# A change to a kernel

A Trainium2 kernel in raw Bass. Each change is traced through the code before it is run; then its result is given, and at the end why.

## The inputs

From the reference program:

~~~python
kernel_name = 'mk_gnn_preln_d2_gnn_r64_76b543'
~~~

The reference program's inputs, by name, type and shape:

~~~text
x: float32 [50000, 256]
src: int32 [12500]
dst: int32 [12500]
edge_attr_16: float32 [12500, 16]
edge_attr_4: float32 [12500, 4]
L0_gnn_W: float32 [256, 256]
L0_gnn_b: float32 [256]
L1_gnn_W_up0: float32 [64, 64]
L1_gnn_W_up1: float32 [64, 64]
L1_gnn_M1: float32 [16, 64]
L1_gnn_M2: float32 [64, 64]
L1_gnn_M3: float32 [64, 64]
L1_gnn_M4: float32 [64, 256]
L1_gnn_W_lin0: float32 [64, 64]
L1_gnn_W_lin1: float32 [64, 64]
L1_gnn_Wsc0: float32 [64, 64]
L1_gnn_Wsc1: float32 [64, 64]
L1_gnn_Wc0: float32 [64, 5]
L1_gnn_Wc1: float32 [64, 4]
L1_gnn_WB0: float32 [64, 64]
L1_gnn_WB1: float32 [64, 64]
L1_gnn_gamma0: float32 [64]
L1_gnn_beta0: float32 [64]
L1_gnn_gamma1: float32 [64]
~~~

## The kernel

This version passes the check below. Parts that the changes do not touch are left out, as marked.

~~~python
from contextlib import ExitStack
import concourse.bass as bass
from concourse import mybir
ALU = mybir.AluOpType
ACT = mybir.ActivationFunctionType
F32 = mybir.dt.float32
BF16 = mybir.dt.bfloat16
F16 = mybir.dt.float16
I32 = mybir.dt.int32
P = 128
N = 50000
E = 12500
D = 256
C = 64
R = 16
J = 4
# ... lines 17 to 20 left out
T = -(-E // P)
T += T % 2
S = T // 2
# ... lines 24 to 26 left out
EDGES = P * T
EPS = 1e-5
INV3 = 3.0 ** -0.5
# ... lines 30 to 35 stand in the diff
        self.b, self.u, self.k, self.n, self.unroll, self.looped = b, u, k, n, unroll, looped
    def at(self, d=0):
        return self.b * self.unroll + (self.u - d)
    def live(self, d=0):
        assert not self.looped or self.k >= d, "more steps have to come before the loop"
        return 0 <= self.k - d < self.n
    def slot(self, d, m):
        return (self.u - d) % m
    def even(self, d):
        return (self.u - d) % 2 == 0
    def half(self, d):
# ... lines 47 to 54 stand in the diff
        for u in range(unroll):
            body(Step(b, u, first * unroll + u, n, unroll, looped=True))
    for s in range(hi * unroll, n + skew):
        body(Step(s // unroll, s % unroll, s, n, unroll))
def run_written_out(n, skew, body):
    for s in range(n + skew):
        body(Step(s // 4, s % 4, s, n, 4))
def run_groups(eng, skew, body):
    run(eng, G, skew, body, first=1, unroll=XS)
class Signal:
    def __init__(self, sem, base=0):
        self.sem, self.base = sem, base
def done(eng, sem, s, d=0, per=1):
    if s.live(d):
        eng.wait_ge(sem.sem, s.at(d) * per + (per + sem.base))
def landed(eng, slots, s, d=0, dmas=1):
    if s.live(d):
        one = slots[s.slot(d, len(slots))]
        eng.wait_ge(one.sem, s.uses(d, len(slots)) * (16 * dmas) + one.base)
def all_landed(eng, slots, n, dmas=1):
    for i, one in enumerate(slots):
        eng.wait_ge(one.sem, 16 * dmas * len(range(i, n, len(slots))) + one.base)
def reused(slots, n, count):
    return [Signal(one.sem, one.base + 16 * len(range(i, n, len(slots)))) for i, one in enumerate(slots)][:count]
class Chain:
    def __init__(self, eng, sem, per=0, i=0, marked=0):
        self.eng, self.sem, self.base, self.per, self.k = eng, sem.sem, i * per + sem.base, per, marked
# ... lines 82 to 84 left out
    def wait(self):
        self.eng.wait_ge(self.sem, self.base + self.k)
# ... lines 87 to 91 left out
def build(nc, x, src, dst, ea16, ea4, W, b, Wup0, Wup1, M1, M2, M3, M4, Wlin0, Wlin1, Wsc0, Wsc1,
          Wc0, Wc1, WB0, WB1, gamma0, beta0, gamma1, out):
    with ExitStack() as ctx:
        def sb(name, shape, dt=F32):
            return ctx.enter_context(nc.sbuf_tensor(name, shape, dt))
        def sem(name):
            return ctx.enter_context(nc.semaphore(name))
        def sems(name, n):
            return [Signal(sem(f"{name}{i}")) for i in range(n)]
# ... lines 101 to 104 left out
        def dram(name, shape, dt=F32):
            return nc.dram_tensor(name, shape, dt, kind="Internal").ap()
        x1_tab = dram("x1_tab", [N + 2 * P, D])
# ... lines 108 to 114 stand in the diff
        ident = sb("ident", [P, P])
        later = sb("later", [P, 2, 2 * P])
        ones = sb("ones", [P, P])
# ... lines 118 to 139 left out
        m_sb = sb("m_sb", [P, 3, P])
        m4_sb = sb("m4_sb", [P, 4 * C])
# ... lines 142 to 145 left out
        src_c = sb("src_c", [P, T])
# ... lines 147 to 157 left out
        ea16_sb = sb("ea16_sb", [P, T * R])
        ea4_sb = sb("ea4_sb", [P, T, 4])
        deg = sb("deg", [P, G * J])
        of_node = sb("of_node", [P, G * J, 2])
        dinv2 = sb("dinv2", [P, G * J])
# ... lines 163 to 169 stand in the diff
        hb = sb("hb", [P, 2, J, D])
        ht = sb("ht", [P, 4, 4 * P])
        x1b = sb("x1b", [P, 2, J * D])
# ... lines 173 to 186 left out
        difference = x1b[:, 0, 0:4 * P].rearrange("p (a e) -> p a e", a=2)
# ... lines 188 to 212 left out
        bias = sb("bias", [P, C])
        bank = [ctx.enter_context(nc.psum_tensor(f"bank{i}", [P, 512], F32)) for i in range(8)]
# ... lines 215 to 220 stand in the diff
        def xj(t, slot, width):
            return t[:, slot, 0:J * width].rearrange("p (j d) -> p j d", j=J)
        def by_component(rows):
            return rows.rearrange("p (c x) -> p x c", x=3)
# ... lines 225 to 235 left out
        edge_loads, loads, mlp_loads = [], [], []
# ... lines 237 to 248 left out
        for to, w0, w1 in ((up_w, Wup0, Wup1), (lin_w, Wlin0, Wlin1), (sc_w, Wsc0, Wsc1)):
            loads += [(to[0:C, 0, 0:C], w0), (to[C:P, 0, C:P], w1), (to[0:C, 1, 0:C], w1), (to[C:P, 1, C:P], w1)]
# ... lines 251 to 258 stand in the diff
        loads += [(g_b[:, i, :], w.partition_broadcast(P)) for i, w in enumerate((gamma0, beta0, gamma1))]
        LOADED, MLP_LOADED = 16 * len(loads), 16 * len(mlp_loads)
        EDGES_LOADED = 16 * len(edge_loads)
        CLEARED = 16 * (S + 2)
        pre = named("pre", "dve_chain consts edges mlp inputs prepared b3 claim_cleared cleared deg root dinv dinv_out")
        cnt = named("cnt", "rbf onehot counted turned0 act0 layer1 act1 layer2 act2 layer3 act3 layer4 weights")
        tpw_out = sems("tpw_out", 2)
        p1 = named("p1", "chain_a chain_b chain_m chain_n stats1 root1 norm1 relu1 turned ht xw x1 stats2 root2 norm2 "
                         "relu2 gram")
        x_in, x1_out, claim_out, node_in, win_in = (sems("x_in", XS), sems("x1_out", 2), sems("claim_out", 1), sems("node_in", 1),
                                                   sems("win_in", 1))
        e1 = named("e1", "own others chain_a chain_b chain_c eq sidx coef stats root norm relu turned ht xw v "
                         "merged add")
        e1_got, e1_out = sems("e1_got", 4), sems("e1_out", 1)
        odd = {n: Signal(p1[n].sem, S * per) for n, per in (("chain_m", 1), ("chain_n", 2), ("stats2", 1), ("root2", 1),
# ... lines 274 to 280 stand in the diff
        fs = named("fs", "chain grams grams_end products z sums var root weights")
        p2 = named("p2", "biased chain_a chain_b stats root norm relu turned ht y out")
        used = reused(x_in, G, XS)
        odd_in = used[:4]
        y_in, y_out = reused(odd_in, S, 4) + used[4:], sems("y_out", 2)
        f = named("f", "chain rows")
        f_in, f_out = reused(y_in, G, 4), sems("f_out", 4)
        for chain, per in (("chain_a", 1), ("chain_b", 1), ("chain_c", 3)):
            e2[chain] = Signal(e1[chain].sem, S * per)
            if chain != "chain_c":
                e3[chain] = Signal(e1[chain].sem, 2 * S * per)
        n_consts = []
        waited = {nc.gpsimd.engine: sem("waited_pool"), nc.tensor.engine: sem("waited_pe"),
                  nc.vector.engine: sem("waited_dve")}
        def settle(eng):
            eng.sem_inc(waited[eng.engine], 1)
        def x1_landed(eng):
            for slot in range(2):
                eng.wait_ge(x1_out[slot].sem, 16 * (slot + 1) * S)
        block = ctx.enter_context(nc.Block())
        @block.gpsimd
        def _(pool):
            g = nc.gpsimd
            n = [0]
            def const(instruction, wait=False):
                n[0] += 1
                instruction.then_inc(pre["consts"].sem, 1)
                if wait:
                    pool.wait_ge(pre["consts"].sem, n[0])
            const(g.memset(ident[:], 0.0), wait=True)
# ... lines 311 to 314 left out
            const(g.memset(later[:, 1, P:2 * P], 1.0), wait=True)
# ... lines 316 to 320 left out
            const(g.memset(node_ok[:], 1.0), wait=True)
# ... lines 322 to 324 left out
            const(g.affine_select(out=v, in_=v, compare_op=ALU.is_gt, fill=0.0, base=N, pattern=[[-NG, G], [-1, J]],
                                  channel_multiplier=-J))
            const(g.iota(iota_h[:], pattern=[[1, G * J]], base=0, channel_multiplier=0,
                         allow_small_or_imprecise_dtypes=True))
# ... lines 329 to 336 stand in the diff
            for t in (ones[:], ones_bf[:], h2b[:, :, :, 0:1], h2[:, :, :, 0:1]):
# ... lines 338 to 354 stand in the diff
            def claim_step(s):
                t = s.k
                if t == 0:
                    pool.wait_ge(pre["prepared"].sem, 1)
                    pool.wait_ge(pre["claim_cleared"].sem, 16)
# ... lines 360 to 364 left out
                if t == 0:
                    pool.wait_ge(pre["dinv_out"].sem, 16)
# ... lines 367 to 378 left out
            def gather(got_sems, s, which, table, free):
                landed(pool, got_sems, s, 4, dmas=2)
# ... lines 381 to 385 left out
            def scatter_add(sm, out_sems, s, d, table):
                if s.live(d):
                    done(pool, sm["add"], s, d)
                    done(pool, sm["sidx"], s, d)
                    landed(pool, out_sems, s, d + 1, dmas=2)
# ... lines 391 to 403 left out
            def e2_step(s):
# ... lines 405 to 407 left out
            pool.wait_ge(pre["cleared"].sem, CLEARED)
# ... lines 409 to 425 left out
            pool.wait_ge(fs["weights"].sem, 1)
# ... lines 427 to 440 left out
        def _(sp):
            for to, what in edge_loads:
                sp.dma_start(to, what).then_inc(pre["edges"].sem, 16)
            sp.wait_ge(pre["consts"].sem, n_consts[1])
            for to, what in loads:
                sp.dma_start(to, what).then_inc(pre["inputs"].sem, 16)
            sp.dma_start(claim_tab.rearrange("(p a) d -> p (a d)", p=P),
                         node_ok[:].bitcast(I32)).then_inc(pre["claim_cleared"].sem, 16)
            for table, end in ((msg_tab, EDGES), (x1_tab, N)):
                sp.dma_start(table[end:end + 2 * P, :].rearrange("(p a) d -> p (a d)", p=P),
# ... lines 451 to 460 stand in the diff
            run(sp, S, 4, tpw_step)
            def p1_step(s):
                if s.live():
                    done(sp, p1["x1"], s, XS, per=2)
                    rows, n = group(x_groups, s)
                    sp.dma_start(big[0:n, s.slot(0, XS), 0:J * D], rows).then_inc(x_in[s.slot(0, XS)].sem, 16)
                if s.live(4):
                    done(sp, p1["x1"], s, 4, per=2)
                    rows, n = group(x1_groups, s, 4)
                    sp.dma_start(rows, x1b[0:n, s.slot(4, 2), :]).then_inc(x1_out[s.slot(4, 2)].sem, 16)
                    if not s.even(4):
                        sp.dma_start(x1_odd[s.half(4), 0:n, :], x1b[0:n, 1, :]).then_inc(x1_out[1].sem, 16)
            run_groups(sp, 4, p1_step)
            def odd_step(s):
                if s.live():
                    done(sp, odd["relu2"], s, 4)
                    n = TAILP if s.k == S - 1 else P
                    sp.dma_start(big[0:n, s.slot(0, 4), :], x1_odd[s.at(), 0:n, :]
                                 ).then_inc(odd_in[s.slot(0, 4)].sem, 16)
# ... lines 480 to 491 stand in the diff
            def e3_step(s):
                if s.live():
                    done(sp, e3["m_turned"], s, 4)
                    sp.dma_start(msg_in[:, s.slot(0, 4)].rearrange("p a d -> p (a d)"),
                                 msg_rows[:, bass.ds(s.at() * (2 * D), 2 * D)]
# ... lines 497 to 500 left out
                if s.k == S:
                    for k in range(4):
                        sp.dma_start(big[:, k, :], x1_groups[0][k]).then_inc(y_in[k].sem, 16)
# ... lines 504 to 508 left out
            def p2_step(s):
# ... lines 510 to 516 left out
                if s.live():
                    done(sp, p2["out"], s, XS, per=2)
                    rows, n = group(x1_groups, s)
                    sp.dma_start(big[0:n, s.slot(0, XS), :], rows).then_inc(y_in[s.slot(0, XS)].sem, 16)
                if s.live(6):
                    done(sp, p2["out"], s, 6, per=2)
                    rows, n = group(out_groups, s, 6)
                    sp.dma_start(rows, x1b[0:n, s.slot(6, 2), 0:J * D]).then_inc(y_out[s.slot(6, 2)].sem, 16)
            run_groups(sp, 6, p2_step)
            all_landed(sp, eo_out, S)
            def f_step(s):
                if s.live():
                    a = s.slot(0, 4)
                    done(sp, f["rows"], s, 4)
                    sp.dma_start(big[:, a, 0:2 * D], edge_o[s.at()]).then_inc(f_in[a].sem, 16)
                    sp.dma_start(big[:, a, 2 * D:4 * D], edge_x[s.at()]).then_inc(f_in[a].sem, 16)
            run(sp, S, 0, f_step)
            all_landed(sp, y_out, G)
# ... lines 535 to 542 stand in the diff
                    pe.wait_ge(pre["mlp"].sem, MLP_LOADED)
                if s.live():
                    a = s.slot(0, 2)
                    done(pe, cnt["onehot"], s, 0)
                    for i in range(2):
                        for which in range(2):
                            o = onehot[:, a, i, which, :]
# ... lines 550 to 577 stand in the diff
                return mm(gram[half:half + C, 0:b.shape[-1]], a, b, start=False, stop=False)
            def add_group(rows):
                for j in range(J):
                    h = rows[:, j, :]
# ... lines 582 to 596 left out
            def p1_step(s):
                if s.live(2):
                    turn_group(p1, s)
                if s.live(5) and s.even(5):
                    pe.wait_ge(p1["relu2"].sem, s.half(5) + 1)
                    settle(pe)
                    add_group(h2b[:, (s.u - 5) // 2 % 2])
                if s.live(2):
                    for q in range(2):
# ... lines 606 to 608 left out
                        mm(bank[2 + q][:], ones_bf[:], b3[:], start=True, stop=False)
                        for j in range(2):
                            y = bank[2 + q][:, j * D:(j + 1) * D]
                            for k in range(2):
                                last = mm(y, ht[:, q, (2 * j + k) * P:(2 * j + k + 1) * P], w_sb[:, k, :],
# ... lines 614 to 624 stand in the diff
            def turn(h, to, ready):
                for i in range(2):
                    for k in range(2):
                        last = nc.tensor.transpose(to[:, (2 * i + k) * P:(2 * i + k + 1) * P],
                                                   h[:, i, k * P:(k + 1) * P], ident[:])
# ... lines 630 to 636 left out
            def e1_step(s):
# ... lines 638 to 652 left out
                if s.live(2):
                    done(pe, e1["ht"], s, 2)
                    done(pe, e1["v"], s, 3)
                    mm(bank[2][:], ones_bf[:], b3[:], start=True, stop=False)
                    for i in range(2):
                        y = bank[2][:, i * D:(i + 1) * D]
                        for k in range(2):
                            last = mm(y, ht[:, 0, (2 * i + k) * P:(2 * i + k + 1) * P], w_sb[:, k, :],
# ... lines 661 to 673 stand in the diff
                    done(pe, e2["add"], s, 5)
                    merge(e2, s, 4, msg_in[:, s.slot(4, 4)], bank[7])
                if s.live(2):
                    done(pe, e2["ht"], s, 2)
                    done(pe, e2["message"], s, 4)
                    for i in range(2):
                        for k in range(2):
                            last = mm(bank[2 + s.slot(2, 2)][:, i * D + k * P:i * D + (k + 1) * P],
# ... lines 682 to 687 stand in the diff
                        h, w = h2[:, s.slot(2, 2), i, :], hw[:, s.slot(2, 2), i, :]
                        add_product(gram0, i, w[:, 0:C], h[:, 0:C + 1])
# ... lines 690 to 697 stand in the diff
                    landed(pe, msg_got, s, 2)
                    done(pe, e3["mt"], s, 3)
                    turn(msg_in[:, s.slot(2, 4)], bank[1], e3["m_turned"])
# ... lines 701 to 747 left out
            mm(bank[3][:, 0:5 * C], ones[:], row_sb[:], start=True, stop=True).then_inc(fs["sums"].sem, 1)
            pe.wait_ge(fs["weights"].sem, 1)
            def p2_step(s):
                if s.live(2):
                    turn_group(p2, s)
                if s.live(3):
                    for q in range(2):
# ... lines 755 to 757 left out
                        for j in range(2):
                            for k in range(2):
                                y = bank[2 + q][:, j * D + k * P:j * D + (k + 1) * P]
                                at = slice((2 * j + k) * P, (2 * j + k + 1) * P)
                                last = mm(y, ht[:, 2 * s.slot(3, 2) + q, at], fin_w[:, k, :], start=True, stop=True)
# ... lines 763 to 765 left out
        def _(act):
            s_act = nc.scalar.activation
# ... lines 768 to 790 stand in the diff
            s_act(deg[:], deg[:], ACT.Sqrt).then_inc(pre["root"].sem, 1)
            act.wait_ge(pre["dinv"].sem, 1)
            act.dma_start(node_tab.rearrange("(g p j) a -> p g (j a)", p=P, j=J),
                          of_node[:].rearrange("p (g j) a -> p g (j a)", j=J)).then_inc(pre["dinv_out"].sem, 16)
# ... lines 795 to 801 left out
            def root_group(a):
                s_act(sd[:, 1, a, 0:J], mv[:, 1, a, 0:J, 1], ACT.Sqrt, bias=eps_col[:]).then_inc(p1["root2"].sem, 1)
            def p1_step(s):
# ... lines 805 to 810 left out
                if s.live(2):
                    for q in range(2):
# ... lines 813 to 815 left out
                        nc.scalar.copy(ht[:, q, :], bank[q][:]).then_inc(p1["ht"].sem, 1)
# ... lines 817 to 824 left out
                if s.live(3) and s.even(3):
                    act.wait_ge(p1["stats2"].sem, s.half(3) + 1)
# ... lines 827 to 830 left out
                if s.live(3) and s.even(3):
                    act.wait_ge(p1["norm2"].sem, s.half(3) + 1)
                    if s.live(7):
                        act.wait_ge(p1["gram"].sem, s.half(7) + 1)
# ... lines 835 to 841 left out
            def merged_rows(sm, out_sems, s, d, merged):
                done(act, sm["merged"], s, d)
                landed(act, out_sems, s, d + 4, dmas=2)
                nc.scalar.copy(addb[:, s.slot(d, 4), :, 0:D], merged[:].rearrange("p (a d) -> p a d", a=2)
                               ).then_inc(sm["add"].sem, 1)
            def e1_step(s):
                if s.live(3):
# ... lines 849 to 855 left out
                    last.then_inc(e1["v"].sem, 1)
                if s.live(2):
                    done(act, e1["turned"], s, 2)
                    done(act, e1["xw"], s, 3)
                    nc.scalar.copy(ht[:, 0, :], bank[0][:]).then_inc(e1["ht"].sem, 1)
# ... lines 861 to 866 left out
                if s.live(1):
# ... lines 868 to 873 left out
                    last.then_inc(e1["relu"].sem, 1)
                if s.live():
                    root(e1, "", 0, s.slot(0, 2), 2, s)
                if s.live(2):
                    done(act, odd["stats2"], s, 2)
                    root_group((s.slot(2, 2) + S) % 2)
                if s.live(3):
                    for j in range(2, J):
                        last = relu_group(a2, j, xj(big, s.slot(3, 4), D)[:, j, :])
                    last.then_inc(p1["relu2"].sem, 1)
# ... lines 884 to 889 stand in the diff
                    done(act, e2["up"], s, 3)
                    nc.scalar.copy(ht[:, 0, :], bank[0][:]).then_inc(e2["ht"].sem, 1)
                if s.live(1):
                    a = s.slot(1, 2)
                    done(act, e2["norm"], s, 1)
# ... lines 895 to 900 left out
                if s.live(1):
                    done(act, e2["others"], s, 1)
                    done(act, e2["own"], s, 1)
# ... lines 904 to 910 stand in the diff
                    done(act, e2["relu"], s, 1)
                    for i in range(2):
                        last = s_act(hw[:, a, i, :], h2[:, a, i, 1:ROW], ACT.Identity,
                                     scale=node_edge[:, bass.ds(s.at(1) * 2 + i, 1), 1, 1])
                    last.then_inc(e2["weighted"].sem, 1)
                    done(act, e2["differences"], s, 1)
                    s_act(eq[:, s.slot(1, 4)], difference, ACT.Relu, bias=ones[:, 0:1], scale=-1.0
# ... lines 918 to 924 stand in the diff
                    done(act, e3["a_done"], s, 3)
                    done(act, e3["b"], s, 5)
                    A = a_bank[a]
                    s_act(asq[:, a].rearrange("p k e -> p (k e)"), A[:], ACT.Square)
                    s_act(term[:, a, 0, :], A[:, 0:P], ACT.Identity, bias=cw[:, 0:1], scale=cw[:, 1:2])
                    s_act(term[:, a, 1, :], A[:, 0:P], ACT.Identity, bias=cw[:, 5:6], scale=cw[:, 6:7]
                          ).then_inc(e3["a"].sem, 1)
                if s.live(2):
                    done(act, e3["m_turned"], s, 2)
                    done(act, e3["a_done"], s, 3)
                    nc.scalar.copy(mt, bank[1][:]).then_inc(e3["mt"].sem, 1)
                if s.live(2):
                    done(act, e3["turned"], s, 2)
                    done(act, e3["o_done"], s, 6)
                    nc.scalar.copy(ht[:, s.slot(2, 4), :], bank[0][:]).then_inc(e3["ht"].sem, 1)
# ... lines 940 to 958 left out
            def p2_step(s):
# ... lines 960 to 968 left out
                for q in range(2):
                    if s.live(1):
                        relu_row(hb[:, a, q, :], xj(big, s.slot(1, XS), D)[:, q, :], rs[:, 0, a], q)
                    if s.live(2):
# ... lines 973 to 975 left out
                        nc.scalar.copy(ht[:, 2 * s.slot(2, 2) + q, :], bank[q][:]).then_inc(p2["ht"].sem, 1)
# ... lines 977 to 984 left out
        def _(dve):
            v = nc.vector
            link = Chain(dve, pre["dve_chain"])
            dve.wait_ge(pre["consts"].sem, n_consts[0])
            dve.wait_ge(pre["edges"].sem, EDGES_LOADED)
# ... lines 990 to 1016 left out
            v.tensor_copy(int_b[:], int_a[:]).then_inc(pre["prepared"].sem, 1)
# ... lines 1018 to 1028 left out
            def onehot_step(s):
                if s.live():
# ... lines 1031 to 1038 left out
                    last.then_inc(cnt["onehot"].sem, 1)
            run(dve, S, 0, onehot_step)
            dve.wait_ge(pre["inputs"].sem, LOADED)
            dve.wait_ge(pre["consts"].sem, n_consts[1])
# ... lines 1043 to 1047 left out
            v.tensor_copy(b3[:, D:2 * D], b3[:, 0:D]).then_inc(pre["b3"].sem, 1)
            dve.wait_ge(cnt["counted"].sem, S)
            ends, starts = bank[0][:, 0:G * J], bank[1][:, 0:G * J]
            v.tensor_scalar(deg[:], ends, 1.0, None, ALU.add).then_inc(pre["deg"].sem, 1)
# ... lines 1052 to 1059 left out
            dve.wait_ge(pre["root"].sem, 1)
            link(v.reciprocal(dinv, deg[:]))
            v.tensor_tensor(dinv2[:], dinv, dinv, ALU.mult).then_inc(pre["dinv"].sem, 1)
            dve.wait_ge(pre["dinv"].sem, 1)
            def moments(sm, chain, k, rows, s, d=0):
                one = Chain(dve, sm[chain], 1, s.at(d))
                for j, row in enumerate(rows):
                    last = v.bn_stats(st[:, k, j, :], row)
                one.mark(last)
                return one
            def mean_variance(sm, one, signal, k, a, n):
                one.wait()
                settle(dve)
                for j in range(n):
                    last = v.bn_aggr(mv[:, k, a, j, :], st[:, k, j, :])
                last.then_inc(sm[signal].sem, 1)
                one.end()
            def one_over(sm, a, n, s, d):
                one = Chain(dve, sm["chain_b"], 1, s.at(d))
                done(dve, sm["root1" if sm is p1 else "root"], s, d)
                one.mark(v.reciprocal(rs[:, 0, a, 0, 0:n], sd[:, 0, a, 0:n]))
                return one
            def minus_mean(sm, one, a, n):
                one.wait()
                v.scalar_tensor_tensor(out=rs[:, 0, a, 1, 0:n], in0=mv[:, 0, a, 0:n, 0], scalar=-1.0,
                                       in1=rs[:, 0, a, 0, 0:n], op0=ALU.mult, op1=ALU.mult
                                       ).then_inc(sm["norm1" if sm is p1 else "norm"].sem, 1)
                one.end()
            def p1_step(s):
# ... lines 1089 to 1101 left out
                if kept:
                    one = Chain(dve, p1["chain_n"], 2, s.half(3))
                    dve.wait_ge(p1["root2"].sem, s.half(3) + 1)
                    one.mark(v.reciprocal(rs[:, 1, a, 0, :], sd[:, 1, a, :]))
                if s.live():
                    sums = Chain(dve, p1["chain_a"], 1, s.at())
# ... lines 1108 to 1112 left out
                if s.live(2):
                    x1 = xj(x1b, s.slot(2, 2), D)
                    landed(dve, x1_out, s, 4, dmas=1 if s.even(4) else 2)
                    if s.live(4) and s.even(4):
                        dve.wait_ge(p1["relu2"].sem, s.half(4) + 1)
# ... lines 1118 to 1139 left out
                if s.live():
                    norm = one_over(p1, s.slot(0, 2), J, s, 0)
# ... lines 1142 to 1151 left out
            def same_index(sm, s, d):
                done(dve, sm["others"], s, d)
                done(dve, sm["merged"], s, d + 4)
                for i in range(2):
                    last = v.tensor_scalar(eq[:, s.slot(d, 4), i, :], spread[s.slot(d, 2)][:, 0:2 * P],
                                           own[:, s.slot(d, 2), i:i + 1], None, ALU.is_equal)
                last.then_inc(sm["eq"].sem, 1)
# ... lines 1159 to 1174 left out
            def scatter_to(sm, one, out_sems, s, d, end):
                one.wait()
                landed(dve, out_sems, s, d + 4, dmas=2)
                v.tensor_tensor(sidx[:, s.slot(d, 4), :], sidx_f[:], trash[:, end, :], ALU.add).then_inc(sm["sidx"].sem, 1)
                one.end()
            def edge_moments(sm, got_sems, s, dmas):
                landed(dve, got_sems, s, 0, dmas=dmas)
                return moments(sm, "chain_a", 0, [xg[:, s.slot(0, 4), i, 0:D] for i in range(2)], s)
            def take_own(sm, s, index):
                done(dve, sm["others"], s, 2)
                if sm is e2:
                    done(dve, e2["differences"], s, 2)
                    v.tensor_scalar(own[:, s.slot(0, 2), 2:4], pair(index, s), -1.0, None, ALU.mult)
                v.tensor_copy(own[:, s.slot(0, 2), 0:2], pair(index, s)).then_inc(sm["own"].sem, 1)
                done(dve, sm["own"], s, 0)
# ... lines 1190 to 1195 left out
            one(v.tensor_tensor(lead[:], lead_f[:], valid[:], ALU.mult))
            one(v.scalar_tensor_tensor(out=lead_f[:], in0=dst_f[:], scalar=-float(NOWHERE), in1=lead[:],
                                       op0=ALU.add, op1=ALU.mult))
# ... lines 1199 to 1233 stand in the diff
                    done(dve, e1["v"], s, 5)
                    c = pair(node_edge, s, 1)
                    v.tensor_tensor(coef[:, s.slot(1, 4), :], c[:, :, 0, 0], c[:, :, 1, 0], ALU.mult
                                    ).then_inc(e1["coef"].sem, 1)
# ... lines 1238 to 1241 left out
            def e2_step(s):
                message = s.live(3)
                if s.live():
                    take_own(e2, s, dst_c)
                if s.live(1):
                    norm = one_over(e2, s.slot(1, 2), 2, s, 1)
# ... lines 1248 to 1254 stand in the diff
                    s1 = pair(ea4_sb, s, 3)[:, :, 1:4].unsqueeze(3).to_broadcast([P, 2, 3, C])
                    s0 = [ea4_sb[:, bass.ds(s.at(3) * 2 + i, 1), 0] for i in range(2)]
                    one.mark(v.tensor_tensor(products[:], up[:, :, 1:4, :], s1, ALU.mult))
                if s.live(1):
                    minus_mean(e2, norm, s.slot(1, 2), 2)
                if s.live():
                    sums = edge_moments(e2, e2_got, s, 2)
# ... lines 1262 to 1284 left out
                if message:
# ... lines 1286 to 1293 left out
                    v.scalar_tensor_tensor(out=m[:, :, 0, :], in0=tmp_b[:], scalar=INV3, in1=m[:, :, 0, :],
                                           op0=ALU.mult, op1=ALU.add).then_inc(e2["message"].sem, 1)
                    one.end()
            run(dve, S, 3, e2_step)
            def e3_step(s):
                if s.live(1):
                    norm = one_over(e3, s.slot(1, 2), 2, s, 1)
                if s.live():
                    sums = edge_moments(e3, e3_got, s, 2)
# ... lines 1303 to 1332 left out
            def statistics():
# ... lines 1334 to 1344 left out
                dve.wait_ge(fs["sums"].sem, 1)
# ... lines 1346 to 1366 left out
                v.tensor_tensor(bias[:], g_b[:, 1, :], bias[:], ALU.subtract).then_inc(fs["weights"].sem, 1)
            dve.wait_ge(e3["relu"].sem, e3["relu"].base + S)
            def p2_step(s):
                if s.k == 2:
                    statistics()
                if s.live():
                    landed(dve, y_in, s)
                    sums = moments(p2, "chain_a", 0, [xj(big, s.slot(0, XS), D)[:, j, :] for j in range(J)], s)
# ... lines 1375 to 1390 left out
                if s.live():
                    norm = one_over(p2, s.slot(0, 2), J, s, 0)
# ... lines 1393 to 1400 left out
            def f_step(s):
                if s.live():
# ... lines 1403 to 1416 left out
                    v.tensor_tensor(result[:, :, 0:C], o[:, :, 0:C], x1[:, :, 0:C], ALU.add).then_inc(f["rows"].sem, 1)
# ... lines 1418 to 1438 left out
~~~

## The check

Each version is built for the chip and then run in the instruction-level simulator with its race detector on. The run must end, and the outputs must be finite and agree with the reference within bounds. A version can fail by a data race, a semaphore race, a deadlock, NaN or inf, wrong values, a read of memory that it has not written, or a refusal by the build. The simulator fills memory that was never written with NaN and refuses most reads of bytes that still belong to an earlier tile.

## Change 1, to the kernel above

~~~diff
--- before.py
+++ after.py
@@ -30,6 +30,7 @@
 XS = 8
 NOWHERE = 1 << 20
 SUMS = 5 * C // 2
+EVEN = (S + 1) // 2
 assert TAIL == TAILP * J and 0 < LASTP < T
 class Step:
     def __init__(self, b, u, k, n, unroll, looped=False):
@@ -47,8 +48,8 @@
         return self.b * (self.unroll // 2) + (self.u - d) // 2
     def uses(self, d, m):
         return self.b * (self.unroll // m) + (self.u - d) // m + 1
-def run(eng, n, skew, body, first=2, unroll=4):
-    hi = n // unroll - (1 if n % unroll == 0 else 0)
+def run(eng, n, skew, body, first=2, unroll=4, ahead=0):
+    hi = (n - ahead) // unroll - (1 if (n - ahead) % unroll == 0 else 0)
     for s in range(first * unroll):
         body(Step(s // unroll, s % unroll, s, n, unroll))
     with eng.Fori(first, hi, 1) as b:
@@ -108,7 +109,7 @@
         msg_tab = dram("msg_tab", [EDGES + 2 * P, D])
         claim_tab = dram("claim_tab", [G * NG, 1], I32)
         node_tab = dram("node_tab", [G * NG, 2])
-        tpw_tab = dram("tpw_tab", [S, P, 2 * D])
+        tpw_tab = dram("tpw_tab", [EVEN, P, 2 * D])
         edge_o = dram("edge_o", [S, P, 2 * D])
         edge_x = dram("edge_x", [S, P, 2 * D])
         x1_odd = dram("x1_odd", [S, P, J * D])
@@ -163,7 +164,7 @@
         alone = sb("alone", [P, G * J])
         no_dst = sb("no_dst", [P, G * J])
         onehot = sb("onehot", [P, 2, 2, 2, P + G * J], BF16)
-        rbf = sb("rbf", [P, 2, 2, C])
+        rbf = sb("rbf", [P, 2 * R])
         mlp_t = sb("mlp_t", [P, 4, P])
         tpb = sb("tpb", [P, 2, 2, 4, C])
         big = sb("big", [P, XS, J * D])
@@ -215,6 +216,9 @@
         gram0, gram1 = bank[4][:, 0:P], bank[4][:, P:2 * P]
         spread = (bank[6], bank[1])
         a_bank, o_bank = (bank[2], bank[3]), (bank[6], bank[5])
+        mlp_early = [bank[i][:, 0:P] for i in (2, 3, 6, 7)] + [bank[i][:, 0:D] for i in (4, 5)]
+        mlp_late = ([bank[5 + i % 2][:, i // 2 * P:(i // 2 + 1) * P] for i in range(4)] +
+                    [bank[i][:, D:2 * D] for i in (5, 6)])
         f_o = big[:, 0:4, 0:2 * D].rearrange("p s (a d) -> p s a d", a=2)
         f_x = big[:, 0:4, 2 * D:4 * D].rearrange("p s (a d) -> p s a d", a=2)
         f_rows = [hb[:, a // 2, a % 2 * 2:a % 2 * 2 + 2, :] for a in range(4)]
@@ -251,8 +255,8 @@
         for i, w in enumerate((WB0, WB1)):
             loads += [(wb_w[0:C, i, 0:C], w), (wb_w[C:P, i, C:P], w)]
         loads += [(sc_twice[half, i, :], w) for half in (slice(0, C), slice(C, P)) for i, w in enumerate((Wsc0, Wsc1))]
-        for half in (slice(0, C), slice(C, P)):
-            mlp_loads += [(m_sb[half.start:half.start + R, 0, half], M1), (m_sb[half, 1, half], M2),
+        for i, half in enumerate((slice(0, C), slice(C, P))):
+            mlp_loads += [(m_sb[i * R:(i + 1) * R, 0, half], M1), (m_sb[half, 1, half], M2),
                       (m_sb[half, 2, half], M3), (m4_sb[half, :], M4)]
         for half in (slice(0, C), slice(C, P)):
             loads += [(cw[half, 0:5], Wc0), (cw[half, 5:9], Wc1)]
@@ -274,7 +278,7 @@
                                                             ("norm2", 1), ("relu2", 1), ("gram", 1))}
         e2 = named("e2", "differences chain_m weighted up gram message")
         e2 |= after(e1, "own others eq sidx stats root norm relu turned ht merged add")
-        e2_got, e2_out, tp_in = sems("e2_got", 4), sems("e2_out", 1), sems("tp_in", 2)
+        e2_got, e2_out, tp_in = sems("e2_got", 4), sems("e2_out", 1), sems("tp_in", 1)
         e3 = named("e3", "chain_p chain_l lead lead_now m_turned mt a_done a b o_done o summed")
         e3 |= after(e2, "stats root norm relu turned ht")
         e3_got, eo_out, ex_out, msg_got = sems("e3_got", 4), sems("eo_out", 2), sems("ex_out", 4), sems("msg_got", 4)
@@ -329,8 +333,7 @@
             for i, end in enumerate((N, EDGES)):
                 const(g.iota(trash_i[:, i, :], pattern=[[P, 2]], base=end, channel_multiplier=1))
             const(g.iota(edge_i[:], pattern=[[1, T]], base=0, channel_multiplier=T))
-            for t in (m_sb, rbf):
-                const(g.memset(t[:], 0.0))
+            const(g.memset(m_sb[:], 0.0))
             n_consts.append(n[0])
             for t in (up_w, lin_w, sc_w, wb_w, zeros, addb):
                 const(g.memset(t[:], 0.0))
@@ -338,17 +341,6 @@
                 const(g.memset(t, 1.0))
             const(g.memset(eps_col[:], EPS))
             n_consts.append(n[0])
-            def rbf_step(s):
-                if s.live():
-                    if s.k == 0:
-                        pool.wait_ge(pre["consts"].sem, n_consts[1])
-                        pool.wait_ge(pre["edges"].sem, EDGES_LOADED)
-                    done(pool, cnt["turned0"], s, 2)
-                    settle(pool)
-                    g.tensor_copy(rbf[:, s.slot(0, 2), :, 0:R],
-                                  ea16_sb[:, bass.ds(s.at() * (2 * R), 2 * R)].rearrange("p (a r) -> p a r", a=2)
-                                  ).then_inc(cnt["rbf"].sem, 1)
-            run(pool, S, 0, rbf_step)
             def pace(n):
                 if n % 4 == 0 and n // 4 > 3:
                     pool.wait_ge(p1["x1"].sem, 2 * (n // 4 - 3))
@@ -451,10 +443,11 @@
                              zeros[:, 0:2 * D]).then_inc(pre["cleared"].sem, 16)
             m = msg_tab[0:EDGES, :].rearrange("(p t) d -> p (t d)", t=T)
             def tpw_step(s):
-                if s.live(4):
-                    done(sp, cnt["weights"], s, 4)
-                    sp.dma_start(tpw_tab[s.at(4)], tpb[:, s.slot(4, 2)].rearrange("p a k c -> p (a k c)")
-                                 ).then_inc(tpw_out[s.slot(4, 2)].sem, 16)
+                if s.live(4) and s.even(4):
+                    sp.wait_ge(cnt["weights"].sem, s.half(4) + 1)
+                    slot = (s.u - 4) // 2 % 2
+                    sp.dma_start(tpw_tab[s.half(4)], tpb[:, slot].rearrange("p a k c -> p (a k c)")
+                                 ).then_inc(tpw_out[slot].sem, 16)
                 if s.live():
                     n = 2 * D
                     sp.dma_start(m[:, bass.ds(s.at() * n, n)], zeros[:, 0:n]).then_inc(pre["cleared"].sem, 16)
@@ -480,12 +473,12 @@
             sp.wait_ge(p1["x1"].sem, 2 * G)
             x1_landed(sp)
             run(sp, S, 0, odd_step)
-            all_landed(sp, tpw_out, S)
+            all_landed(sp, tpw_out, EVEN)
             def tp_step(s):
-                if s.live():
+                if s.live() and s.even(0):
                     done(sp, e2["message"], s, 2)
-                    sp.dma_start(tpb[:, s.slot(0, 2)].rearrange("p a k c -> p (a k c)"),
-                                 tpw_tab[s.at()]).then_inc(tp_in[s.slot(0, 2)].sem, 16)
+                    sp.dma_start(tpb[:, 0].rearrange("p a k c -> p (a k c)"), tpw_tab[s.half(0)]
+                                 ).then_inc(tp_in[0].sem, 16)
             run(sp, S, 0, tp_step)
             all_landed(sp, e2_out, S, dmas=2)
             msg_rows = msg_tab[0:EDGES, :].rearrange("(p t) d -> p (t d)", t=T)
@@ -535,8 +528,25 @@
         @block.tensor
         def _(pe):
             mm = nc.tensor.matmul
-            layers = ((cnt["turned0"], bank[2]), (cnt["layer1"], bank[3]), (cnt["layer2"], bank[6]),
-                      (cnt["layer3"], bank[7]))
+            def mlp_product(s, d, layer, banks, first):
+                i = s.half(d) + first
+                free = "weights" if layer == 4 else f"act{layer}"
+                if layer > 0:
+                    pe.wait_ge(cnt[f"act{layer - 1}"].sem, i + 1)
+                if first or s.live(d + 2):
+                    pe.wait_ge(cnt[free].sem, i)
+                if layer == 0:
+                    pe.wait_ge(cnt["rbf"].sem, i + 1)
+                    nc.tensor.transpose(banks[0][0:2 * R, :], rbf[:], ident[:]).then_inc(cnt["turned0"].sem, 1)
+                elif layer < 4:
+                    rows = 2 * R if layer == 1 else P
+                    mm(banks[layer], m_sb[0:rows, layer - 1, :], mlp_t[0:rows, layer - 1, :], start=True, stop=True
+                       ).then_inc(cnt[f"layer{layer}"].sem, 1)
+                else:
+                    for a in range(2):
+                        half = slice(a * C, (a + 1) * C)
+                        last = mm(banks[4 + a], mlp_t[half, 3, :], m4_sb[half, :], start=True, stop=True)
+                    last.then_inc(cnt["layer4"].sem, 1)
             def count_step(s):
                 if s.k == 0:
                     pe.wait_ge(pre["consts"].sem, n_consts[0])
@@ -550,28 +560,14 @@
                             last = mm(bank[which][:, 0:G * J], o[:, 0:P], o[:, P:P + G * J],
                                       start=(s.k == 0 and i == 0), stop=(s.k == S - 1 and i == 1))
                     last.then_inc(cnt["counted"].sem, 1)
-                    done(pe, cnt["rbf"], s, 0)
-                    done(pe, cnt["act0"], s, 1)
-                    nc.tensor.transpose(bank[2][:, 0:P], rbf[:, a].rearrange("p a r -> p (a r)"), ident[:]
-                                        ).then_inc(cnt["turned0"].sem, 1)
-                for i in range(3):
-                    if s.live(i + 1):
-                        done(pe, cnt[f"act{i}"], s, i + 1)
-                        done(pe, cnt[f"act{i + 1}"], s, i + 2)
-                        mm(layers[i + 1][1][:, 0:P], m_sb[:, i, :], mlp_t[:, i, :], start=True, stop=True
-                           ).then_inc(cnt[f"layer{i + 1}"].sem, 1)
-                if s.live(4):
-                    done(pe, cnt["act3"], s, 4)
-                    done(pe, cnt["weights"], s, 5)
-                    for i in range(2):
-                        half = slice(i * C, (i + 1) * C)
-                        last = mm(bank[4 + i][:, 0:D], mlp_t[half, 3, :], m4_sb[half, :], start=True, stop=True)
-                    last.then_inc(cnt["layer4"].sem, 1)
+                for layer in range(5):
+                    if s.live(layer) and s.even(layer):
+                        mlp_product(s, layer, layer, mlp_early, 0)
             run(pe, S, 4, count_step)
             pe.wait_ge(pre["consts"].sem, n_consts[1])
             pe.wait_ge(pre["inputs"].sem, LOADED)
             pe.wait_ge(pre["b3"].sem, 1)
-            done(pe, cnt["weights"], Step(0, S - 1, S - 1, S, 4))
+            pe.wait_ge(cnt["weights"].sem, EVEN)
             mm(bank[4][:, 0:2 * P], zeros[:, 0:P], zeros[:, 0:2 * P], start=True, stop=False)
             def add_product(gram, n, a, b):
                 half = n % 2 * C
@@ -614,11 +610,11 @@
                                           start=False, stop=(j == 1 and k == 1))
                         last.then_inc(p1["xw"].sem, 1)
             run_groups(pe, 5, p1_step)
-            def spread_own(sm, s):
+            def spread_own(sm, s, banks=2):
                 done(pe, sm["own"], s, 0)
                 done(pe, sm["eq"], s, 2)
                 for i in range(2):
-                    last = mm(spread[s.slot(0, 2)][:, i * P:(i + 1) * P],
+                    last = mm(spread[s.slot(0, 2) if banks == 2 else 1][:, i * P:(i + 1) * P],
                               own[:, s.slot(0, 2), i:i + 1].to_broadcast([P, P]), ident[:],
                               start=True, stop=True)
                 last.then_inc(sm["others"].sem, 1)
@@ -661,13 +657,17 @@
                                       start=False, stop=(i == 1 and k == 1))
                     last.then_inc(e1["xw"].sem, 1)
             run(pe, S, 4, e1_step)
+            def late_mlp(s):
+                for layer in range(5):
+                    if s.live(layer - 2) and not s.even(layer - 2):
+                        if layer % 2:
+                            pe.wait_ge(cnt["weights"].sem, EVEN + s.half(layer - 2) + (layer - 3) // 2)
+                        mlp_product(s, layer - 2, layer, mlp_late, EVEN)
             def e2_step(s):
                 if s.live(2):
                     done(pe, e2["relu"], s, 2)
                     done(pe, e2["ht"], s, 3)
                     turn(h2[:, s.slot(2, 2), :, 1:ROW], bank[0], e2["turned"])
-                if s.live():
-                    spread_own(e2, s)
                 if s.live(4):
                     done(pe, e2["message"], s, 4)
                     done(pe, e2["eq"], s, 4)
@@ -682,6 +682,11 @@
                                       ht[:, 0, (2 * i + k) * P:(2 * i + k + 1) * P], up_w[:, k, :], start=True,
                                       stop=True)
                     last.then_inc(e2["up"].sem, 1)
+                if s.live():
+                    done(pe, e2["differences"], s, 1)
+                    spread_own(e2, s, 1)
+                late_mlp(s)
+                if s.live(2):
                     done(pe, e2["weighted"], s, 2)
                     settle(pe)
                     for i in range(2):
@@ -690,8 +695,10 @@
                         for c in range(1, 4):
                             last = add_product(gram1, i + c, w[:, c * C:(c + 1) * C], h[:, 1 + c * C:1 + (c + 1) * C])
                     last.then_inc(e2["gram"].sem, 1)
-            run(pe, S, 4, e2_step)
+            late_mlp(Step(0, -1, -1, S, 4))
+            run(pe, S, 4, e2_step, ahead=2)
             pe.wait_ge(e2["add"].sem, e2["add"].base + S)
+            pe.wait_ge(cnt["weights"].sem, S)
             mm(bank[7][:, 0:2 * SUMS], zeros[:, 0:P], zeros[:, 0:2 * SUMS], start=True, stop=False)
             def e3_step(s):
                 if s.live(2):
@@ -768,23 +775,36 @@
             act.wait_ge(pre["consts"].sem, n_consts[0])
             for to, what in mlp_loads:
                 act.dma_start(to, what).then_inc(pre["mlp"].sem, 16)
+            def mlp_act(s, d, layer, banks, first, slot):
+                i = s.half(d) + first
+                if layer < 4 and (first or s.live(d + 2)):
+                    act.wait_ge(cnt[f"layer{layer + 1}"].sem, i)
+                if layer == 0:
+                    act.wait_ge(cnt["turned0"].sem, i + 1)
+                    nc.scalar.copy(mlp_t[0:2 * R, 0, :], banks[0][0:2 * R, :]).then_inc(cnt["act0"].sem, 1)
+                    return
+                act.wait_ge(cnt[f"layer{layer}"].sem, i + 1)
+                if layer < 4:
+                    s_act(mlp_t[:, layer, :], banks[layer], ACT.Silu).then_inc(cnt[f"act{layer}"].sem, 1)
+                else:
+                    for a in range(2):
+                        last = nc.scalar.copy(tpb[:, slot, a].rearrange("p k c -> p (k c)"), banks[4 + a])
+                    last.then_inc(cnt["weights"].sem, 1)
+            def take_rbf(s, d, first):
+                i = s.half(d) + first
+                if first or s.live(d + 2):
+                    act.wait_ge(cnt["turned0"].sem, i)
+                nc.scalar.copy(rbf[:], ea16_sb[:, bass.ds(s.at(d) * (2 * R), 2 * R)]).then_inc(cnt["rbf"].sem, 1)
             def count_step(s):
-                if s.live():
-                    done(act, cnt["turned0"], s, 0)
-                    done(act, cnt["layer1"], s, 1)
-                    nc.scalar.copy(mlp_t[:, 0, :], bank[2][:, 0:P]).then_inc(cnt["act0"].sem, 1)
-                for i, from_ in ((1, bank[3]), (2, bank[6]), (3, bank[7])):
-                    if s.live(i):
-                        done(act, cnt[f"layer{i}"], s, i)
-                        done(act, cnt[f"layer{i + 1}"], s, i + 1)
-                        s_act(mlp_t[:, i, :], from_[:, 0:P], ACT.Silu).then_inc(cnt[f"act{i}"].sem, 1)
-                if s.live(4):
-                    done(act, cnt["layer4"], s, 4)
-                    landed(act, tpw_out, s, 6)
-                    for i in range(2):
-                        last = nc.scalar.copy(tpb[:, s.slot(4, 2), i].rearrange("p k c -> p (k c)"),
-                                              bank[4 + i][:, 0:D])
-                    last.then_inc(cnt["weights"].sem, 1)
+                if s.live() and s.even(0):
+                    take_rbf(s, 0, 0)
+                for layer in range(5):
+                    if s.live(layer) and s.even(layer):
+                        nth = (s.u - layer) // 2
+                        if layer == 4 and s.live(8):
+                            act.wait_ge(tpw_out[nth % 2].sem, 16 * (s.b + nth // 2))
+                        mlp_act(s, layer, layer, mlp_early, 0, nth % 2)
+            act.wait_ge(pre["edges"].sem, EDGES_LOADED)
             run(act, S, 4, count_step)
             act.wait_ge(pre["consts"].sem, n_consts[1])
             act.wait_ge(pre["deg"].sem, 1)
@@ -884,6 +904,14 @@
                 if s.live(3):
                     merged_rows(e1, e1_out, s, 3, bank[3])
             run(act, S, 3, e1_step)
+            def late_mlp(s):
+                if s.live(-3) and not s.even(-3):
+                    take_rbf(s, -3, EVEN)
+                for layer in range(5):
+                    if s.live(layer - 2) and not s.even(layer - 2):
+                        if layer == 4:
+                            done(act, e2["message"], s, 4)
+                        mlp_act(s, layer - 2, layer, mlp_late, EVEN, 1)
             def e2_step(s):
                 if s.live(2):
                     done(act, e2["turned"], s, 2)
@@ -904,7 +932,7 @@
                     done(act, e2["eq"], s, 2)
                     done(act, e2["merged"], s, 5)
                     for i in range(2):
-                        last = s_act(difference[:, i, :], spread[s.slot(1, 2)][:, 0:2 * P], ACT.Square,
+                        last = s_act(difference[:, i, :], spread[1][:, 0:2 * P], ACT.Square,
                                      bias=own[:, s.slot(1, 2), 2 + i:3 + i])
                     last.then_inc(e2["differences"].sem, 1)
                 if s.live(1):
@@ -918,7 +946,11 @@
                           ).then_inc(e2["eq"].sem, 1)
                 if s.live(4):
                     merged_rows(e2, e2_out, s, 4, bank[7])
-            run(act, S, 4, e2_step)
+                late_mlp(s)
+            all_landed(act, tpw_out, EVEN)
+            late_mlp(Step(0, -2, -2, S, 4))
+            late_mlp(Step(0, -1, -1, S, 4))
+            run(act, S, 4, e2_step, ahead=3)
             def e3_step(s):
                 if s.live(3):
                     a = s.slot(3, 2)
@@ -1199,35 +1231,36 @@
             one(v.tensor_scalar(final_idx[:], lead_f[:], float(NOWHERE), None, ALU.add))
             v.tensor_scalar(lead_f[:], lead[:], 1.0, None, ALU.mult).then_inc(e3["lead"].sem, 1)
             def e1_step(s):
+                if s.live():
+                    take_own(e1, s, src_c)
+                if s.live(1):
+                    norm = one_over(e1, s.slot(1, 2), 2, s, 1)
+                    same_index(e1, s, 1)
+                    minus_mean(e1, norm, s.slot(1, 2), 2)
+                if s.live(2):
+                    landed(dve, odd_in, s, 2)
+                    group_sums = moments(odd, "chain_m", 1, [xj(big, s.slot(2, 4), D)[:, j, :] for j in range(J)],
+                                         s, 2)
                 if s.live(3):
                     a3 = (s.slot(3, 2) + S) % 2
                     group_norm = Chain(dve, odd["chain_n"], 2, s.at(3))
                     done(dve, odd["root2"], s, 3)
                     group_norm.mark(v.reciprocal(rs[:, 1, a3, 0, :], sd[:, 1, a3, :]))
-                if s.live():
-                    take_own(e1, s, src_c)
+                if s.live(2):
+                    mean_variance(odd, group_sums, "stats2", 1, (s.slot(2, 2) + S) % 2, J)
                 if s.live(3):
                     group_norm.wait()
                     group_norm.mark(v.tensor_tensor(rs[:, 1, a3, 1, :], rs[:, 1, a3, 0, :],
                                                     alone[:, bass.ds(s.at(3) * (2 * J) + J, J)], ALU.mult))
-                if s.live(1):
-                    norm = one_over(e1, s.slot(1, 2), 2, s, 1)
-                    same_index(e1, s, 1)
-                    minus_mean(e1, norm, s.slot(1, 2), 2)
+                if s.live():
+                    sums = edge_moments(e1, e1_got, s, 2)
                 if s.live(3):
                     group_norm.wait()
                     v.scalar_tensor_tensor(out=rs[:, 1, a3, 2, :], in0=mv[:, 1, a3, :, 0], scalar=-1.0,
                                            in1=rs[:, 1, a3, 1, :], op0=ALU.mult, op1=ALU.mult
                                            ).then_inc(odd["norm2"].sem, 1)
                     group_norm.end()
-                if s.live(2):
-                    landed(dve, odd_in, s, 2)
-                    group_sums = moments(odd, "chain_m", 1, [xj(big, s.slot(2, 4), D)[:, j, :] for j in range(J)],
-                                         s, 2)
-                if s.live(2):
-                    mean_variance(odd, group_sums, "stats2", 1, (s.slot(2, 2) + S) % 2, J)
-                if s.live():
-                    sums = edge_moments(e1, e1_got, s, 2)
+                if s.live():
                     mean_variance(e1, sums, "stats", 0, s.slot(0, 2), 2)
                 if s.live(1):
                     last_ones = count_later(e1, s, 1)
@@ -1248,7 +1281,10 @@
                 if message:
                     one = Chain(dve, e2["chain_m"], 4, s.at(3))
                     done(dve, e2["up"], s, 3)
-                    landed(dve, tp_in, s, 3)
+                    if s.even(3):
+                        dve.wait_ge(tp_in[0].sem, 16 * (s.half(3) + 1))
+                    else:
+                        dve.wait_ge(cnt["weights"].sem, EVEN + s.half(3) + 1)
                     w = tpb[:, s.slot(3, 2)]
                     up = bank[2 + s.slot(3, 2)][:].rearrange("p (a k c) -> p a k c", a=2, k=4)
                     m = msg_in[:, s.slot(3, 4), :, 0:D].rearrange("p a (k c) -> p a k c", k=4)
~~~

### Trace

1. Hunks in order.
   - `EVEN = (S+1)//2`; E=12500 gives T=98, S=49, EVEN=25, so 24 odd steps.
   - `run` gains `ahead`.
   - `tpw_tab` shrinks to [EVEN,...]; `rbf` becomes [P, 32] F32.
   - `mlp_early` and `mlp_late` bank views are added.
   - `mlp_loads` places M1 at rows 0:16 and 16:32 of `m_sb[:,0]`; `tp_in` has one semaphore.
   - Pool loses the rbf memset and `rbf_step`.
   - SP stores even steps' weights and reloads them into `tpb[:,0]`.
   - PE gets `mlp_product`, the new `count_step`, `spread_own(banks)`, `late_mlp` and a reordered `e2_step`.
   - ACT gets `mlp_act`, `take_rbf` and `late_mlp`.
   - DVE's `e1_step` is reordered, and the wait for `tpb` is split by parity.

2. Loop bounds. With n=49, unroll 4, ahead=0: hi = 12, and the loop covers k=8..47. PE e2 has ahead=2: 47//4 = 11, remainder 3, hi=11, so k=8..43. ACT has ahead=3: 46//4=11, hi=11, the same. Inside the loop `s.live(-2)` tests `0 <= k+2 < n`, where k is first*unroll+u = 8..11 and passes; at run time the largest is 43+2=45<49. The tail starts at s=44 with real k. The assert `self.k >= d` holds for negative d.

3. Parity and halves for negative d. `half(d)` is b*2+(u-d)//2. For d=-2, k=-1: Step(0,-1,-1): (−1+2)//2=0, even(-2) tests 1%2, odd, so layer 0 of edge step 1, i = 0+25. For d=-1, u=-1: value 0, even, skipped. Layer 1 of step 1 is at k=0, layer 2 at k=1, layer 3 at k=2, layer 4 at k=3. DVE needs step 1's weights when s.live(3), k=4. That order fits.

4. Early products. Layer L of even step 2i runs at k=2i+L, i=`half(L)`. Layer 0: `s.live(2)` makes PE wait act0>=i, and rbf>=i+1. ACT `take_rbf` waits turned0>=i before overwriting. At k=2, i=1: act0>=1 is ACT's copy out of bank 2. Layer 1 waits act0>=i+1 and act1>=i. Layer 4 waits act3>=i+1 and weights>=i. Each closes. The ACT side before writing `mlp_t[:,layer]` waits layer(L+1)>=i, PE's last read. For L=0, `mlp_t[0:32,0]` is read by layer 1; closed by `cnt["layer1"]`>=i.

5. Do PE and ACT cycle? PE k=0: transpose waits rbf 1; ACT has take_rbf at k=0. PE k=1: layer1 waits act0>=1. At PE k=2, layer 0 waits act0>=1 and rbf>=2; ACT k=2 take_rbf waits turned0>=1. No cycle.

6. Tail of early. run goes to n+skew: 49+4=53 steps, so k=52 handles L=4 of step 48, i=24, weights reaches 25=EVEN. `pe.wait_ge(cnt["weights"].sem, EVEN)` matches.

7. `tpw_out` counting. ACT at k=2i+4 uses slot i%2, which store i-2 must have left; `s.live(8)` means step k-8, i>=2. `nth=(u-4)//2`; k=8: b=2,u=0, nth=-2, nth%2=0, wait 16*(2-1)=16: store 0 landed. k=10: u=2, nth=-1, nth%2=1, nth//2=-1, 16*(1): store 1. k=12: b=3: 32. Correct. For k=8, slot (u-4)//2%2=0, while half = 4-2=2, slot 0. Correct. At the tail k=52: b=13,u=0, wait 16*12=192; slot 0 had stores 0,2..22 = 12. Live(8) at k=50 is 42<49, at 52 is 44. Fine. SP skew for `run(sp, S, 4, tpw_step)` reaches k=52. `all_landed(tpw_out, EVEN)`: 13 and 12 stores.

8. M1 rows and stale data: transpose of rbf [128,32] to `banks[0][0:32,:]`, in_ K=128, out 32 partitions. Matmul uses K=32 from `m_sb[0:32,0]`; row 0:16 cols 0:64 M1, 16:32 cols 64:128 M1; zeros by memset. `sp`/ACT loads begin after consts n_consts[0], which includes the m_sb memset. PE waits MLP_LOADED under s.k of an elided condition. rbf is fully written by the copy: no memset needed. The ACT reads ea16 after `pre["edges"]`. Its dynamic ds on F32 is fine.

9. Late i values. Layer L of odd step 2j+1 at k=2j+1+L-2, i=25+j. PE `first` truthy: waits free>=i, act(L-1)>=i+1, all early ones covered. ACT take_rbf for step 2j+1 at k=2j-2; Step(-2): live(-3): 1, odd(-3): yes, `s.at(-3)`= 0+(-2+3)=1. `bass.ds` with an int works. half=0. Good. ACT order: Step(-2) does take_rbf only (L=0: live(-2) is 0, even, skip). Step(-1): live(-3)=2 even; L=0 step 1: act0. Matches PE Step(-1).

10. Late banks. L0: bank5[0:128], L1: bank6[0:128], L2: bank5[128:256], L3: bank6[128:256], L4: bank5[256:512] and bank6[256:512]. Who shares banks 5 and 6 in e2? `spread` moved to bank 1 only; e2 gram uses bank 4; merge bank 7; up banks 2 and 3; turn bank 0. The e1 spread used bank 6, whose readers are DVE same_index and ACT none printed. Bank collision: PE writing bank 5 or 6 while ACT reads it. Per k: parity of k-L+2 odd: odd k has L=0,2,4; even k has L=1,3.

11. Odd k PE: L0 writes bank 5, ACT then reads it; L2 next writes bank 5. Does PE's L2 write wait for ACT's L0 read at the same k? L0 at k has i; L2 waits act1>=i2+1 where i2=i-1, and act2>=i2. ACT's program order at k: take_rbf at even k, L0 act (reads bank 5), L2, L4. PE's L2 write at k may run while ACT reads L0 from bank 5 at k: act1>=i happened in the previous k, so that does not order it. Do any waits? `if layer % 2` wait only covers odd layers. That looks like a suspected PE write in bank 5 columns 128:256 against an ACT read of bank 5 columns 0:128, same quadrants (transpose output 0:32).

12. Check whether anything else orders it. PE at k issues L0 transpose, then L2 matmul, then L4 into banks 5 and 6, with waits rbf, act0>=i (before), act1>=i, act2>=i-1, act3>=i-1, weights>=i-2. ACT, after turned0>=i+1, reads bank 5. PE's L2 needs only act1>=(i-1)+1, already reached at k-1. Nothing waits act0>=i+1. So the matmul into bank 5 and ACT's copy of bank 5 are unordered. The same holds for L4: its bank-5 write needs act3 of k-1 only, while ACT reads L0 and L2 from bank 5. Even k: L1 writes bank 6, L3 writes bank 6; L3 waits `weights` and act2>=i3+1, not act1. ACT reads L1 while PE writes L3.

13. Does the odd-layer wait exist for this class? For L=1 at k: `EVEN + half(-1) + (1-3)//2` = EVEN+half-1: it waits for L4's read of bank 6 of k-1. L4 at k-1 has step 2j' with k-1=2j'+3, and L1 at k=2j: j'=j-2, weights = EVEN+j-1. It matches. So the author did guard bank 6 across k. For bank 5 across k (L0 next odd k versus L4), weights>=EVEN+j-1 at the preceding even k covers it. Only same-k pairs in one bank lack a wait.

14. Does the earlier code place such pairs in one bank anywhere guarded by the checker's rule? The Trainium skill states that a TensorE write and a ScalarE read on the same bank × quadrant at once raise `PSUM_COLLISION`, also with disjoint columns. Is it reachable? k=1: L0 (step 3) transposes to bank 5 and L2 (step 1) follows directly; ACT's copy begins only after turned0 rises. PE's L2 needs act1>=26, reached at k=0, and the free act2>=25. So PE writes bank 5 within nanoseconds of the transpose while ACT reads it. The overlap is likely on any schedule. The next pair, first in the code, needs no rare timing.

15. Other places. The reload of `tpb[:,0]`: SP waits e2 message done at distance 2, the previous even reader. ACT late writes `tpb[:,1]` after e2 message at 4: L4 at k for step k-2 replaces step k-4, closed. Initial late write: `all_landed(tpw_out)` on ACT precedes. PE e2 `spread_own` on bank 1 waits differences at 1 and eq at 2; DVE e2 has no printed spread read beyond elided lines. DVE's e1 reorder keeps chain_n across chain_m, distinct semaphores; `rs[:,1]` and `mv[:,1]` slots a3 and its opposite are disjoint. No deadlock appears: ACT's L4 wait on message k-4 is available.

16. Weighing. The unordered PE write and ACT read of banks 5 and 6 within one e2 step is the leading fault; a checker that follows byte ranges alone would let it pass, since the columns are disjoint, but the check counts a bank conflict among the races. The e2 reordering and counts otherwise hold. The forecast is a data race by PSUM bank conflict, first at the late MLP's layer 2 against the copy of layer 0, around k=1.

Verdict before the run: it fails with a data race (chance of passing: 36 in 100).

### Result

The version failed with a data race.

~~~text
PsumBankConflict: PSUM bank conflict (core 0): Activation READ(bank5) and the earlier PE WRITE(bank5) both use PSUM bank 5, partitions 0-31, and nothing orders them: the earlier instruction is PE instruction #4422 and engine Activation is only synchronized with PE instructions through #4421.
Prior Instruction I-6358 :  PE Matmult wait:S[cnt_act2]>=25 out=[dt.float32@bank5_set+128:[[512, 128], [1, 128]]] in=[dt.float32@mlp_t_set+128:[[512, 128], [1, 128]], dt.float32@m_sb_set+128:[[384, 128], [1, 128]]] start_tensor_calc=True stop_tensor_calc=True tile_size=(128, 128) tile_position=(0, 0)  update:S[cnt_layer2]++1
Current Instruction I-9134 : ACT TensorCopy wait:S[cnt_turned0]>=27 out=[dt.float32@mlp_t_set:[[512, 32], [1, 128]]] in=[dt.float32@bank5_set:[[512, 32], [1, 128]]]  update:S[cnt_act0]++1
~~~

## Trying a fix

Steps 11 and 12 found this. The prior instruction, `cnt_act2` >= 25, is layer 2 into `bank5`; the current one, `cnt_turned0` >= 27, is layer 0's copy. Layers 2, 3 and 4 must each wait for the copy of layer 0, 1 or 2 of the same step.

~~~diff
--- before.py
+++ after.py
@@ -663,4 +663,6 @@
                         if layer % 2:
                             pe.wait_ge(cnt["weights"].sem, EVEN + s.half(layer - 2) + (layer - 3) // 2)
+                        if layer > 1 and s.live(layer - 4):
+                            pe.wait_ge(cnt[f"act{layer - 2}"].sem, EVEN + s.half(layer - 4) + 1)
                         mlp_product(s, layer - 2, layer, mlp_late, EVEN)
             def e2_step(s):
~~~

At k=1 the added wait is `act0` >= 27, exactly the copy named; layers 3 and 4 gain the same, and existing `weights` and `act` waits order neighbouring steps. The new risk is a deadlock: TensorE now waits for ScalarE's `late_mlp` of the same step. The printed ScalarE waits need only TensorE work issued earlier, so none is expected. Left-out waits, or a second fault behind the first, remain possible. Chance of passing: 84 in 100.

The patched version passed the check.

The run confirms that the `act` waits remove the reported conflict and that no deadlock follows; the patched version was not run on a chip. It cures the fault by ordering same-bank pairs, for bank 6 as well, though no run tested those waits separately. Given up is the overlap of late layers 2 to 4 with ScalarE's reads of late layers 0 to 2 in the same loop step. "copy" fits layer 0; layers 1 and 2 are read by `ACT.Silu`. No further printed place needs mending.

## Why change 1 failed

The PSUM page of the Trainium skill gives the deciding rule: guard PSUM by bank × quadrant, not by address. Before the change no layer's write needed that guard against another layer's reader, because the MLP's layers 0 to 3 had `bank[2]`, `bank[3]`, `bank[6]` and `bank[7]` and layer 4 had banks 4 and 5; `mlp_early` keeps such a split. `mlp_late` does not, and a chip is exposed whenever a late layer's write overlaps in time with the read of another late layer in the same bank and quadrant.

The trace in hindsight. Steps 11 and 12 decided it, and step 14 picked the reported pair. Step 13 has a false detail: it says that layer 4 at k-1 has "step 2j'", but with k-1=2j'+3 it is edge step 2j'+1; its count EVEN+j-1 and its conclusion hold. Step 8 calls the condition for `MLP_LOADED` elided, but the diff prints it as `if s.k == 0:`. Step 8 is also wrong that SP's loads all begin after `n_consts[0]`, since the printed loop over `edge_loads` waits for nothing; its conclusion about `m_sb` holds, because ScalarE issues `mlp_loads` after that wait. Step 15 leaned on left-out lines for spread readers. In step 14, "within nanoseconds" and "likely on any schedule" were guesses about timing. The result bears out step 16: the checker counts disjoint columns of one bank as a conflict. Step 12's bank 6 pair, layers 1 and 3, is not named by the message; the patched version orders it by the same added line.

To carry over. When several matmul outputs are packed into the same quadrants of one PSUM bank, check that any two accesses to them by different engines are ordered, since disjoint columns do not separate them.
